# A change to a kernel

A Trainium2 kernel in raw Bass. Each change is traced through the code before it is run; then its result is given, and at the end why.

## The inputs

From the reference program:

~~~python
kernel_name = 'mk_adj_ffn_d2_adj_r2_13e86f'
~~~

The reference program's inputs, by name, type and shape:

~~~text
x: float32 [128, 128, 128]
adj: int32 [128, 128]
L0_gnn_W: float32 [128, 128]
L0_gnn_a: float32 [256, 1]
L0_ffn_gamma: float32 [128]
L0_ffn_beta: float32 [128]
L0_ffn_Wr: float32 [128, 8]
L0_ffn_br: float32 [8]
L0_ffn_W1: float32 [8, 128, 256]
L0_ffn_b1: float32 [8, 256]
L0_ffn_W2: float32 [8, 256, 128]
L0_ffn_b2: float32 [8, 128]
L1_gnn_W: float32 [128, 128]
L1_gnn_a: float32 [256, 1]
L1_ffn_router_w: float32 [32, 128]
L1_ffn_router_b: float32 [32]
L1_ffn_W1: float32 [32, 128, 32]
L1_ffn_b1: float32 [32, 32]
L1_ffn_W2: float32 [32, 32, 128]
L1_ffn_b2: float32 [32, 128]
~~~

## The kernel

This version passes the check below. Parts that the changes do not touch are left out, as marked.

~~~python
from contextlib import ExitStack
import concourse.bass as bass
from concourse import mybir
F32 = mybir.dt.float32
F32R = mybir.dt.float32r
BF16 = mybir.dt.bfloat16
I32 = mybir.dt.int32
U32 = mybir.dt.uint32
ALU = mybir.AluOpType
ACT = mybir.ActivationFunctionType
AX = mybir.AxisListType
P = 128
NGRAPH = 128
G = 4
T = G * P
NGROUP = NGRAPH // G
E0, H0 = 8, 256
C0 = H0 // P
E1, H1 = 32, 32
NCH = E1 * H1 // P
SLOTS = 8
assert E0 == SLOTS and NCH == SLOTS
EPS = 1e-5
SLOPE = (0.2, 0.01)
MASKED = -1e30
LAG = dict(A=0, a=1, B=2, C=3, D=4, E=5, e=6, F=7, M=8, O=9)
NITER = NGROUP + LAG["O"]
NTURN = NGROUP + LAG["F"] - LAG["C"]
FIRST = 12
class At:
    def __init__(self, j, p, lag, total=NGROUP):
        self.j, self.p, self.lag, self.total = j, p, lag, total
        self.n = 2 * j + (p - lag)
        self.fixed = isinstance(j, int)
    @property
    def par(self):
        return (self.p - self.lag) % 2
    @property
    def half(self):
        return self.j + (self.p - self.lag) // 2
    def live(self):
        return not self.fixed or 0 <= self.n < self.total
    def before(self, k):
        return At(self.j, self.p, self.lag + k, self.total)
    def count(self, per, k):
        if not self.fixed:
            return per * self.n + k
        if self.n < 0:
            return None
        return per * self.total if self.n >= self.total else per * self.n + k
def stages(j, p):
    at = {k: At(j, p, lag) for k, lag in LAG.items()}
    at["W"] = At(j, p, LAG["C"], NTURN)
    return at
def program(nc, x, adj, W_0, a_0, gamma, beta, Wr, br, W1_0, b1_0, W2_0, b2_0,
            W_1, a_1, rw, rb, W1_1, b1_1, W2_1, b2_1, out):
    ctx = ExitStack()
    with ctx:
        def sb(name, shape, dt=F32):
            return ctx.enter_context(nc.sbuf_tensor(name, shape, dt))
        def pb(name):
            return ctx.enter_context(nc.psum_tensor(name, [P, T], F32))
        sems = {}
        def sem(name):
            if name not in sems:
                sems[name] = ctx.enter_context(nc.semaphore(name))
            return sems[name]
        def after(eng, name, g, per=1, k=1):
            v = g.count(per, k)
            if v is not None:
                eng.wait_ge(sem(name), v)
        def settle():
            nc.vector.memset(spare[:, :], 0.0)
        WCOL = 3 * E1
        NWB = 4
        ident = sb("ident", [P, P])
        identb = sb("identb", [P, P], BF16)
        mask = [sb(f"mask{l}", [P, P], BF16) for l in range(2)]
        Wg = [sb(f"Wg{l}", [P, P + 1]) for l in range(2)]
        wa = sb("wa", [P, 2, 2])
        ones = sb("ones", [P, P])
        wa2rep = [sb(f"wa2rep{l}", [P, P]) for l in range(2)]
        gcol = sb("gcol", [P, 1])
        bcol = sb("bcol", [P, 1])
        b1col = sb("b1col", [P, E0 * C0])
        b1row = sb("b1row", [E0 * C0, P])
        wr_sb = sb("wr_sb", [P, E0])
        brow = sb("brow", [P, E0])
        rw_row = sb("rw_row", [E1, P])
        rwT = sb("rwT", [P, E1])
        rbrow = sb("rbrow", [P, E1])
        iota_i = sb("iota_i", [P, E1], I32)
        iota = sb("iota", [P, E1])
        spare = sb("spare", [P, 1])
        eps = sb("eps", [P, G])
        neghalf = sb("neghalf", [P, G])
        w1hi = sb("w1hi", [P, E0 * H0], F32R)
        w1lo = sb("w1lo", [P, E0 * H0], F32R)
        w2hi = sb("w2hi", [P, E0 * C0, P], F32R)
        w2lo = sb("w2lo", [P, E0 * C0, P], F32R)
        b2col = sb("b2col", [P, E0])
        b2row = sb("b2row", [E0, P])
        v1hi = sb("v1hi", [P, E1 * H1], F32R)
        v1lo = sb("v1lo", [P, E1 * H1], F32R)
        v2hi = sb("v2hi", [P, NCH, P], F32R)
        v2lo = sb("v2lo", [P, NCH, P], F32R)
        c2 = sb("c2", [64, P], F32R)
        sel = sb("sel", [WCOL, E1 * H1], F32R)
        x0 = [sb(f"x0_{p}", [P, G, P]) for p in range(2)]
        x0k = [sb(f"x0k_{p}", [P, G, P]) for p in range(2)]
        x1 = [sb(f"x1_{p}", [P, G, P]) for p in range(2)]
        x2 = [sb(f"x2_{p}", [P, G, P]) for p in range(2)]
        prT = {k: sb(f"prT{k}", [P, T]) for k in "BF"}
        st = {k: sb(f"st{k}", [P, G, 6]) for k in "ACEF"}
        mv = {k: sb(f"mv{k}", [P, G, 2]) for k in "ACEF"}
        ve = {k: sb(f"ve{k}", [P, G]) for k in "ACEF"}
        rs = {k: sb(f"rs{k}", [P, G]) for k in "ACEF"}
        v2t = sb("v2t", [P, 4, G])
        xn = {k: sb(f"xn{k}", [P, G, P]) for k in "AE"}
        xn["C"], xn["F"] = xn["A"], xn["E"]
        xnT = {k: sb(f"xnT{k}", [P, T]) for k in "ACEF"}
        hg = {k: [sb(f"hg{k}{p}", [P, G, P]) for p in range(2)] for k in "AE"}
        s1 = {k: sb(f"s1{k}", [P, G]) for k in "AE"}
        tt = {k: sb(f"tt{k}", [P, G, P]) for k in "AE"}
        em = {k: sb(f"em{k}", [P, G]) for k in "AE"}
        sc = {k: sb(f"sc{k}", [P, G, P]) for k in "AE"}
        pr = {k: sb(f"pr{k}", [P, G, P]) for k in "BF"}
        rsum = {k: sb(f"rsum{k}", [P, G]) for k in "BF"}
        rinv = {k: sb(f"rinv{k}", [P, G]) for k in "BF"}
        z = {k: sb(f"z{k}", [P, G, P]) for k in "BF"}
        zneg = sb("zneg", [P, G, P])
        xhi = {k: [sb(f"xhi{k}{p}", [P, T], F32R) for p in range(2)] for k in "CF"}
        xlo = {k: [sb(f"xlo{k}{p}", [P, T], F32R) for p in range(2)] for k in "CF"}
        lg = {"C": sb("lgC", [P, G, E0]), "F": sb("lgF", [P, G, E1])}
        top = {k: sb(f"top{k}", [P, G, 8]) for k in "CF"}
        idx = {k: sb(f"idx{k}", [P, G, 8], U32) for k in "CF"}
        idf = {k: sb(f"idf{k}", [P, G, 2]) for k in "CF"}
        dif = sb("dif", [P, G])
        th = sb("th", [P, G])
        w01 = sb("w01", [P, 2, G])
        oh2 = sb("oh2", [P, 2, G, E0])
        ohw = sb("ohw", [P, 2, G, E0])
        wb = [sb(f"wb{s}", [P, T]) for s in range(NWB)]
        x1n = sb("x1n", [P, G, P])
        wo = sb("wo", [P, G, P])
        woT = [sb(f"woT{p}", [WCOL, T], F32R) for p in range(2)]
        wT = sb("wT", [P, T])
        with ExitStack() as early:
            def raw(name, shape, dt=F32):
                return early.enter_context(nc.sbuf_tensor(name, shape, dt))
            v1raw = raw("v1raw", [P, E1 * H1])
            v2raw = raw("v2raw", [P, NCH, P])
            selraw = raw("selraw", [WCOL, E1 * H1])
            selhi = raw("selhi", [WCOL, E1 * H1], F32R)
            c2raw = raw("c2raw", [64, P])
            c2hi = raw("c2hi", [64, P], F32R)
            w1raw = raw("w1raw", [P, E0 * H0])
# ... lines 158 to 169 left out
        hhi = [[sb(f"hhi{s}{c}", [P, T], F32R) for c in range(C0)] for s in range(2)]
        hlo = [[sb(f"hlo{s}{c}", [P, T], F32R) for c in range(C0)] for s in range(2)]
        ym = [sb(f"ym{s}", [P, T]) for s in range(2)]
        acc = [sb(f"acc{p}", [P, T]) for p in range(2)]
        ZB = [pb("Z0"), pb("Z1")]
        YB = pb("Y")
        OB = pb("O")
        TP0 = pb("TP0")
        TP1 = pb("TP1")
        HB = pb("H")
        SB = pb("S")
        TPB = dict(A=TP0, B=TP0, C=TP0, E=TP1, F=TP1)
        def g4(t):
            return t[:, :].rearrange("p (g f) -> p g f", g=G)
        def each(body):
            def run(eng, before={}):
                for i in range(FIRST):
                    if i in before:
                        before[i]()
                    body(i // 2, i % 2)
                with eng.Fori(FIRST // 2, NGROUP // 2) as j:
                    for p in range(2):
                        body(j, p)
                for i in range(NGROUP, NITER):
                    body(i // 2, i % 2)
            return run
        def h3(k):
            return (HB if k == "A" else TP1)[:, 0:(G - 1) * (P + 1)].rearrange("p (g f) -> p g f", g=G - 1)
        def h4(k):
            n = "AE".index(k) * (P + 1)
            return TP0[:, n:n + P + 1]
        def half_bank(s, c):
            return ZB[(s + c) % 2]
        def chunk_bank(s):
            return ZB[s % 2]
        def l2_done(eng, g, s):
            if s >= 2:
                after(eng, "d_l2", g, E0, s - 1)
            else:
                after(eng, "d_l2", g.before(1), E0, E0 + s - 1)
        def m2_done(eng, g, s):
            if s >= 2:
                after(eng, "m_l2", g, NCH, s - 1)
            else:
                after(eng, "m_l2", g.before(1), NCH, NCH + s - 1)
        NGRAPHIN, NMIXIN, NMIX2IN = 5, 10, 4
        wrows = nc.dram_tensor("wrows", [2, E0, T], F32, kind="Internal").ap()
        xg = x.rearrange("(n g) t f -> n t g f", g=G)
        og = out.rearrange("(n g) t f -> n t g f", g=G)
        block = ctx.enter_context(nc.Block())
        @block.sync
        def _(sp):
            def graph_const(dst, src):
                sp.dma_start(dst, src).then_inc(sem("graph_in"), 16)
            def mix_const(dst, src):
                sp.dma_start(dst, src).then_inc(sem("mix_in"), 16)
            def mix2_const(dst, src):
                sp.dma_start(dst, src).then_inc(sem("mix2_in"), 16)
            graph_const(adj_i[:, :], adj)
            graph_const(Wg[0][:, 0:P], W_0)
            graph_const(Wg[1][:, 0:P], W_1)
            for l, a in enumerate((a_0, a_1)):
                graph_const(arow[:, l, :, :], a.rearrange("(o k f) u -> o k (f u)", o=1, k=2).broadcast_to([P, 2, P]))
            def load_first():
                mix_const(b1row[:, :], b1_0.rearrange("e (c p) -> (e c) p", c=C0))
                mix_const(b2row[:, :], b2_0)
                mix_const(rw_row[:, :], rw)
                mix_const(gcol[:, :], gamma.rearrange("(p u) -> p u", u=1))
                mix_const(bcol[:, :], beta.rearrange("(p u) -> p u", u=1))
                mix_const(wr_sb[:, :], Wr)
                mix_const(brow[:, :], br.rearrange("(u e) -> u e", u=1).broadcast_to([P, E0]))
                mix_const(rbrow[:, :], rb.rearrange("(u e) -> u e", u=1).broadcast_to([P, E1]))
                mix_const(w1raw[:, :].rearrange("p (e h) -> p e h", e=E0), W1_0.rearrange("e d h -> d e h"))
                mix_const(w2raw[:, :, :], W2_0.rearrange("e (c p) d -> p (e c) d", c=C0))
            def load_second():
                mix2_const(v1raw[:, :].rearrange("p (e h) -> p e h", e=E1), W1_1.rearrange("e d h -> d e h"))
                mix2_const(v2raw[:, :, :], W2_1.rearrange("(c q) h d -> (q h) c d", c=NCH))
                for r in range(2):
                    mix2_const(c2raw[32 * r:32 * r + 32, :], b2_1)
                for r in range(2):
                    sp.dma_start(selraw[32 * r:32 * r + 32, :].rearrange("e (f h) -> e f h", f=E1),
                                 b1_1.rearrange("e (u h) -> e u h", u=1).broadcast_to([E1, E1, H1])).then_inc(sem("b1_in"), 16)
            def load(g):
                if g.before(2).live():
                    sp.wait_ge(sem(f"kept{g.par}"), 16 * g.half)
                sp.dma_start(x0[g.par][:, :, :], xg[g.n]).then_inc(sem(f"x0_in{g.par}"), 16)
            def spread(g, e):
                if e == 0:
                    after(sp, "w_out", g, 16, 16)
                elif e >= NWB:
                    after(sp, "ym", g, E0, e - NWB + 1)
                elif e >= 2:
                    after(sp, "ym", g.before(1), E0, E0 + e - NWB + 1)
                sp.dma_start(wb[e % NWB][:, :], wrows[g.par, e:e + 1, :].broadcast_to([P, T])).then_inc(sem(f"wb_in{e % NWB}"), 16)
            @each
            def body(j, p):
                g = At(j, p, LAG["A"])
                if g.live():
                    load(g)
                D = At(j, p, LAG["D"])
                if D.live():
                    after(sp, "woT", At(j, p, LAG["D"], NTURN))
                    sp.dma_start(wrows[D.par, :, :], wT[WCOL:WCOL + E0, :]).then_inc(sem("w_out"), 16)
                    for e in range(NWB):
                        spread(D, e)
                g = At(j, p, LAG["a"])
                if g.live():
                    if g.before(2).live():
                        after(sp, "x1", g.before(2))
                    else:
                        after(sp, "xnA", g)
                    sp.dma_start(x0k[g.par][:, :, :], x0[g.par][:, :, :]).then_inc(sem(f"kept{g.par}"), 16)
                if D.live():
                    spread(D, NWB)
                g = At(j, p, LAG["O"])
                if g.live():
                    after(sp, "fin", g)
                    sp.dma_start(og[g.n], fin[g.par][:, :, :]).then_inc(sem(f"stored{g.par}"), 16)
                if D.live():
                    for e in range(NWB + 1, E0):
                        spread(D, e)
            body(sp, {3: load_first, 5: load_second})
            for p in range(2):
                sp.wait_ge(sem(f"stored{p}"), 16 * (NGROUP // 2))
        @block.gpsimd
        def _(pool):
            pool.memset(neghalf[:, :], -0.5)
            pool.memset(eps[:, :], EPS)
            pool.memset(ident[:, :], 0.0).then_inc(sem("zeroed"), 1)
            pool.wait_ge(sem("zeroed"), 1)
            pool.affine_select(out=ident[:, :], in_=ident[:, :], compare_op=ALU.not_equal, fill=1.0, base=0,
                               pattern=[[-1, P]], channel_multiplier=1).then_inc(sem("ident"), 1)
            pool.iota(iota_i[:, :], pattern=[[1, E1]], base=0, channel_multiplier=0).then_inc(sem("iota"), 1)
            def bias_rows():
                pool.wait_ge(sem("b1_in"), 32)
                pool.wait_ge(sem("masked"), 1)
                pool.wait_ge(sem("iota"), 1)
                for r in range(3):
                    if r:
                        pool.wait_ge(sem("sel_raw"), r)
                    part = selraw[32 * r:32 * r + 32, :].rearrange("e (f h) -> e f h", f=E1)
                    pool.affine_select(out=part, in_=part, compare_op=ALU.is_equal, fill=0.0, base=0,
                                       pattern=[[-1, E1], [0, H1]], channel_multiplier=1).then_inc(sem("sel_raw"), 1)
                pool.wait_ge(sem("sel_raw"), 3)
            def first_lo():
                pool.wait_ge(sem("w_hi"), 2)
                pool.tensor_tensor(w2lo[:, :, :], w2raw[:, :, :], w2hi[:, :, :].bitcast(F32),
                                   ALU.subtract).then_inc(sem("w2_lo"), 1)
            def second_lo():
                pool.wait_ge(sem("v_hi"), 1)
                pool.tensor_tensor(v1lo[:, :], v1raw[:, :], v1hi[:, :].bitcast(F32), ALU.subtract)
                pool.tensor_tensor(v2lo[:, :, :], v2raw[:, :, :], v2hi[:, :, :].bitcast(F32),
                                   ALU.subtract).then_inc(sem("v_lo"), 1)
            def rstd(k, g):
                after(pool, f"moments{k}", g)
                pool.tensor_tensor(ve[k][:, :], mv[k][:, :, 1], eps[:, :], ALU.add).then_inc(sem(f"var_eps{k}"), 1)
                after(pool, f"var_eps{k}", g)
                if k != "C":
                    after(pool, f"xn{k}", g.before(1))
                    pool.tensor_tensor(rs[k][:, :], ve[k][:, :], neghalf[:, :], ALU.pow).then_inc(sem(f"rstd{k}"), 1)
                    return
                c = [v2t[:, n, :] for n in range(4)]
                pool.tensor_tensor(c[0], ve[k][:, :], neghalf[:, :], ALU.pow).then_inc(sem("second"), 1)
                after(pool, "second", g, 5, 1)
                pool.tensor_tensor(c[1], c[0], c[0], ALU.mult).then_inc(sem("second"), 1)
                after(pool, "second", g, 5, 2)
                pool.tensor_tensor(c[2], c[1], mv[k][:, :, 1], ALU.mult).then_inc(sem("second"), 1)
                after(pool, "second", g, 5, 3)
                pool.tensor_tensor(c[1], c[2], eps[:, :], ALU.add).then_inc(sem("second"), 1)
                after(pool, "second", g, 5, 4)
                pool.tensor_tensor(c[3], c[1], neghalf[:, :], ALU.pow).then_inc(sem("second"), 1)
                after(pool, "second", g, 5, 5)
                after(pool, f"xn{k}", g.before(1))
                pool.tensor_tensor(rs[k][:, :], c[0], c[3], ALU.mult).then_inc(sem(f"rstd{k}"), 1)
            def round_rest(k, g):
                after(pool, f"xhi{k}", g)
                user, n = ("d_l1", E0 * C0) if k == "C" else ("m_l1", NCH)
                after(pool, user, g.before(2), n, n)
                pool.tensor_tensor(xlo[k][g.par][:, :], xnT[k][:, :], xhi[k][g.par][:, :].bitcast(F32),
                                   ALU.subtract).then_inc(sem(f"xlo{k}"), 1)
            @each
            def body(j, p):
                at = stages(j, p)
                for s in range(SLOTS):
                    g = at["D"]
                    if g.live():
                        after(pool, "hhi1", g, E0, s + 1)
                        l2_done(pool, g, s)
                        pool.tensor_tensor(hlo[s % 2][1][:, :], hid[s % 2][1][:, :], hhi[s % 2][1][:, :].bitcast(F32),
                                           ALU.subtract).then_inc(sem("hlo1"), 1)
                    for k, slot in (("C", 2), ("F", 4), ("E", 5)):
                        if s == slot and at[k].live():
                            rstd(k, at[k])
                    if s == 6 and at["F"].live():
                        round_rest("F", at["F"])
                    g, e = (at["D"].before(1), SLOTS - 1) if s == 0 else (at["D"], s - 1)
                    if g.live() and e >= 1:
                        after(pool, "ym", g, SLOTS, e + 1)
                        if e >= 2:
                            after(pool, "ysum", g, SLOTS - 1, e - 1)
                        to = acc[g.par]
                        pool.tensor_tensor(to[:, :], to[:, :], ym[e % 2][:, :], ALU.add).then_inc(sem("ysum"), 1)
                    if s == 0 and at["A"].live():
                        rstd("A", at["A"])
                    if s == 5 and at["a"].live():
                        g = at["a"]
                        after(pool, "rowmaxA", g)
                        pool.tensor_tensor(sc["A"][:, :, :], sc["A"][:, :, :], em["A"][:, :].unsqueeze(2).broadcast_to([P, G, P]),
                                           ALU.subtract).then_inc(sem("scoreA"), 1)
                    if s == 6 and at["C"].live():
                        round_rest("C", at["C"])
                    g = at["C"]
                    if s == 3 and g.live():
                        after(pool, "x1", g)
                        after(pool, "x2", g.before(2))
                        pool.tensor_tensor(x1[g.par][:, :, :], x1n[:, :, :], ones[:, :].unsqueeze(1).broadcast_to([P, G, P]),
                                           ALU.mult).then_inc(sem("x1c"), 1)
            body(pool, {4: first_lo, 6: bias_rows, 7: second_lo})
        @block.scalar
        def _(act):
            def xT_out(k, g):
                after(act, f"xn_ps{k}", g)
                if k in "AE":
                    after(act, f"s_ps{k}", g.before(1))
                else:
                    after(act, f"lg_ps{k}", g.before(1))
                    after(act, f"xlo{k}", g.before(1))
                if k == "C":
                    act.activation(xnT[k][:, :], TPB[k][:, :], ACT.Identity, scale=gcol[:, 0:1],
                                   bias=bcol[:, 0:1]).then_inc(sem(f"xnT{k}"), 1)
                else:
                    act.activation(xnT[k][:, :], TPB[k][:, :], ACT.Copy).then_inc(sem(f"xnT{k}"), 1)
            def round_rows(k, g):
                after(act, f"xnT{k}", g)
                user, n = ("d_l1", E0 * C0) if k == "C" else ("m_l1", NCH)
                after(act, user, g.before(2), n, n)
                act.activation(xhi[k][g.par][:, :], xnT[k][:, :], ACT.Copy).then_inc(sem(f"xhi{k}"), 1)
            def h_out(k, g):
                after(act, f"h_ps{k}", g)
                after(act, f"att_ps{'B' if k == 'A' else 'F'}", g.before(2))
                act.activation(hg[k][g.par][:, 0:G - 1, :], h3(k)[:, :, 0:P], ACT.Copy)
                act.activation(hg[k][g.par][:, G - 1, :], h4(k)[:, 0:P], ACT.Copy).then_inc(sem(f"h{k}"), 1)
            def prT_out(k, g):
                after(act, f"pr_ps{k}", g)
                after(act, f"att_ps{k}", g.before(1))
                act.activation(prT[k][:, :], TP1[:, :], ACT.Copy).then_inc(sem(f"prT{k}"), 1)
            def exps(at):
                for k, src in (("F", "E"), ("B", "A")):
                    g = at[k]
                    if g.live():
                        after(act, f"score{src}", g)
                        after(act, f"pr_ps{k}", g.before(1))
                        after(act, f"rsum{k}", g.before(1))
                        act.activation(pr[k][:, :, :], sc[src][:, :, :], ACT.Exp).then_inc(sem(f"pr{k}"), 1)
                g = at["C"]
                if g.live():
                    after(act, "zneg", g)
                    act.activation(zneg[:, :, :], zneg[:, :, :], ACT.Exp).then_inc(sem("eneg"), 1)
            @each
            def body(j, p):
                at = stages(j, p)
                for s in range(SLOTS):
                    g = at["D"]
                    if g.live():
                        for c in range(C0):
                            n = C0 * s + c
                            after(act, "d_l1", g, E0 * C0, n + 1)
                            if s >= 2:
                                after(act, f"hlo{c}", g, E0, s - 1)
                            else:
                                after(act, f"hlo{c}", g.before(1), E0, E0 + s - 1)
                            act.activation(hid[s % 2][c][:, :], half_bank(s, c)[:, :], ACT.Gelu,
# ... lines 442 to 451 left out
                    g = at["M"].before(1)
                    if s == 0 and g.live():
                        after(act, "m_l2", g, NCH, NCH)
                        after(act, "out_ps", g.before(1))
# ... lines 456 to 458 left out
                    if s == 1:
                        for k in "ae":
                            after(act, f"s1{k.upper()}", at[k])
                        for k in "ae":
                            if at[k].live():
                                h_out(k.upper(), at[k])
                    if s == 2 and at["A"].live():
                        xT_out("A", at["A"])
                    if s == 2 and at["F"].live():
                        prT_out("F", at["F"])
                    if s == 4:
# ... lines 470 to 473 left out
                    if s == 5:
                        if at["C"].live():
                            round_rows("C", at["C"])
                        if at["F"].live():
                            xT_out("F", at["F"])
                    if s == 6 and at["F"].live():
                        round_rows("F", at["F"])
                    if s == 6 and at["C"].live():
                        after(act, "dif", at["C"])
                        act.activation(th[:, :], dif[:, :], ACT.Tanh, scale=0.5).then_inc(sem("tanh"), 1)
# ... lines 484 to 495 left out
            def round_weights():
                act.wait_ge(sem("mix_in"), 16 * NMIXIN)
                act.activation(w1hi[:, :], w1raw[:, :], ACT.Copy).then_inc(sem("w_hi"), 1)
                act.activation(w2hi[:, :, :], w2raw[:, :, :], ACT.Copy).then_inc(sem("w_hi"), 1)
            def round_second():
                act.wait_ge(sem("mix2_in"), 16 * NMIX2IN)
                act.activation(v1hi[:, :], v1raw[:, :], ACT.Copy)
                act.activation(v2hi[:, :, :], v2raw[:, :, :], ACT.Copy).then_inc(sem("v_hi"), 1)
            def columns():
                act.wait_ge(sem("cols"), 1)
            body(act, {3: round_weights, 4: columns, 6: round_second})
        @block.vector
        def _(dve):
            steps = [0]
            def link(ins):
                steps[0] += 1
                ins.then_inc(sem("setup_v"), 1)
                dve.wait_ge(sem("setup_v"), steps[0])
# ... lines 514 to 521 left out
            for l in range(2):
                dve.tensor_scalar(mask[l][:, :], adj_m[:, l, :], -MASKED, None, ALU.mult)
            link(dve.reduce_sum(wa[:, :, :], wprod[:, :, :, :], AX.X))
            for l in range(2):
                dve.tensor_copy(Wg[l][:, P:P + 1], wa[:, l, 0:1])
                dve.tensor_scalar(wa2rep[l][:, :], ones[:, :], wa[:, l, 1:2], None, ALU.mult)
            dve.wait_ge(sem("ident"), 1)
            dve.tensor_copy(identb[:, :], ident[:, :]).then_inc(sem("graph_consts"), 1)
            def mask_rows():
                dve.memset(selraw[64:WCOL, :], MASKED).then_inc(sem("masked"), 1)
                dve.wait_ge(sem("iota"), 1)
                dve.tensor_copy(iota[:, :], iota_i[:, :])
            def columns():
                dve.wait_ge(sem("cols_ps"), 1)
                dve.tensor_copy(rwT[:, :], YB[:, 0:E1])
                dve.tensor_copy(b2col[:, :], YB[:, E1 + E0 * C0:E1 + E0 * C0 + E0])
                dve.tensor_copy(b1col[:, :], YB[:, E1:E1 + E0 * C0]).then_inc(sem("cols"), 1)
            def first_weights():
                dve.wait_ge(sem("w_hi"), 1)
                dve.tensor_tensor(w1lo[:, :], w1raw[:, :], w1hi[:, :].bitcast(F32), ALU.subtract).then_inc(sem("w1_lo"), 1)
                columns()
            def biases():
                dve.wait_ge(sem("sel_raw"), 3)
                dve.wait_ge(sem("mix2_in"), 16 * NMIX2IN)
                dve.tensor_copy(c2hi[:, :], c2raw[:, :])
                link(dve.tensor_copy(selhi[:, :], selraw[:, :]))
                dve.tensor_copy(c2[0:32, :], c2hi[0:32, :].bitcast(F32))
                dve.tensor_tensor(c2[32:64, :], c2raw[32:64, :], c2hi[32:64, :].bitcast(F32), ALU.subtract)
                dve.tensor_copy(sel[0:32, :], selhi[0:32, :].bitcast(F32))
                dve.tensor_tensor(sel[32:64, :], selraw[32:64, :], selhi[32:64, :].bitcast(F32), ALU.subtract)
                dve.tensor_copy(sel[64:WCOL, :], selhi[64:WCOL, :].bitcast(F32)).then_inc(sem("biases"), 1)
            def biases_and_weights():
                biases()
                dve.wait_ge(sem("v_lo"), 1)
            def stats(k, g, xin):
                for n in range(G):
                    last = dve.bn_stats(st[k][:, n, :], xin[:, n, :])
                last.then_inc(sem(f"stats{k}"), 1)
                after(dve, f"stats{k}", g)
                after(dve, f"rstd{k}", g.before(1))
                settle()
                for n in range(G):
                    last = dve.bn_aggr(mv[k][:, n, :], st[k][:, n, :])
                last.then_inc(sem(f"moments{k}"), 1)
            def norm(k, g, xin):
                after(dve, f"rstd{k}", g)
                after(dve, f"xn_ps{k}", g.before(1))
                for n in range(G):
                    last = dve.tensor_scalar(xn[k][:, n, :], xin[:, n, :], mv[k][:, n, 0:1], rs[k][:, n:n + 1],
                                             ALU.subtract, ALU.mult)
                last.then_inc(sem(f"xn{k}"), 1)
            def s1_out(k, g):
                after(dve, f"h_ps{k}", g)
                after(dve, f"raw{k}", g.before(1))
                dve.tensor_copy(s1[k][:, 0:G - 1], h3(k)[:, :, P])
                dve.tensor_copy(s1[k][:, G - 1:G], h4(k)[:, P:P + 1]).then_inc(sem(f"s1{k}"), 1)
            def raw_scores(k, g):
                after(dve, f"s1{k}", g)
                after(dve, f"s_ps{k}", g)
                after(dve, f"leaky{k}", g.before(1))
                dve.tensor_tensor(tt[k][:, :, :], g4(SB), s1[k][:, :].unsqueeze(2).broadcast_to([P, G, P]),
                                  ALU.add).then_inc(sem(f"raw{k}"), 1)
            def scores(k, g):
                l = "AE".index(k)
                after(dve, f"raw{k}", g)
                after(dve, f"pr{'B' if k == 'A' else 'F'}", g.before(1))
                dve.scalar_tensor_tensor(sc[k][:, :, :], tt[k][:, :, :], SLOPE[l], tt[k][:, :, :], ALU.mult,
                                         ALU.max).then_inc(sem(f"leaky{k}"), 1)
# ... lines 590 to 596 left out
            def row_sums(k, g):
                after(dve, f"pr{k}", g)
                dve.reduce_sum(rsum[k][:, :], pr[k][:, :, :], AX.X).then_inc(sem(f"rsum{k}"), 1)
                after(dve, f"rsum{k}", g)
                after(dve, f"z{k}", g.before(1))
                dve.reciprocal(rinv[k][:, :], rsum[k][:, :]).then_inc(sem(f"rinv{k}"), 1)
            def attended(k, g):
                after(dve, f"rinv{k}", g)
                after(dve, f"att_ps{k}", g)
                if k == "B":
                    after(dve, "x1a", g.before(1))
                dve.tensor_tensor(z[k][:, :, :], g4(HB), rinv[k][:, :].unsqueeze(2).broadcast_to([P, G, P]),
                                  ALU.mult).then_inc(sem(f"z{k}"), 1)
                after(dve, f"z{k}", g)
            def logits(k, g, bias, n):
                after(dve, f"lg_ps{k}", g)
                dve.tensor_tensor(lg[k][:, :, :], SB[:, 0:G * n].rearrange("p (g e) -> p g e", g=G),
                                  bias[:, :].unsqueeze(1).broadcast_to([P, G, n]), ALU.add).then_inc(sem(f"lg{k}"), 1)
                after(dve, f"lg{k}", g)
                settle()
# ... lines 617 to 627 left out
            def body(j, p):
                at = stages(j, p)
                A, B, C, D, E, F, M, O, W = (at[k] for k in "ABCDEFMOW")
                for s in range(SLOTS):
                    if s == 5 and F.live():
                        after(dve, "xn_psE", E.before(1))
                        norm("F", F, x3[F.par])
                    if s == 5 and at["a"].live():
                        scores("A", at["a"])
                    if s == 7 and E.live():
                        after(dve, "xn_psF", F)
                        norm("E", E, x2[E.par])
                    if s == 1:
                        after(dve, "h_psE", at["e"])
                        for k in "ae":
                            if at[k].live():
                                s1_out(k.upper(), at[k])
                        if at["a"].live():
                            raw_scores("A", at["a"])
                    if D.live():
                        after(dve, "hhi0", D, E0, s + 1)
                        l2_done(dve, D, s)
                        dve.tensor_tensor(hlo[s % 2][0][:, :], hid[s % 2][0][:, :], hhi[s % 2][0][:, :].bitcast(F32),
                                          ALU.subtract).then_inc(sem("hlo0"), 1)
                    if M.live():
                        after(dve, "relu", M, NCH, s + 1)
                        m2_done(dve, M, s)
                        dve.scalar_tensor_tensor(rlo[s % 2][:, :], chunk_bank(s)[:, :], 0.0,
                                                 rhi[s % 2][:, :].bitcast(F32), ALU.max,
                                                 ALU.subtract).then_inc(sem("rlo"), 1)
                    g, e = (D.before(1), SLOTS - 1) if s == 0 else (D, s - 1)
                    if g.live():
                        after(dve, "d_l2", g, E0, e + 1)
                        after(dve, f"wb_in{e % NWB}", g, 32, 16 * (e // NWB + 1))
                        if e == 0:
                            after(dve, "y_ps", g.before(2))
                            to = acc[g.par]
                        else:
                            to = ym[e % 2]
                            if e >= 3:
                                after(dve, "ysum", g, SLOTS - 1, e - 2)
                            else:
                                after(dve, "ysum", g.before(1), SLOTS - 1, SLOTS - 1 + min(e - 2, 0))
                        dve.scalar_tensor_tensor(to[:, :], YB[:, :], b2col[:, e:e + 1], wb[e % NWB][:, :], ALU.add,
                                                 ALU.mult).then_inc(sem("ym"), 1)
                    if s == 0 and A.live():
                        dve.wait_ge(sem(f"x0_in{A.par}"), 16 * (A.half + 1))
                        stats("A", A, x0[A.par])
                        after(dve, "xn_psC", C.before(1))
                        norm("A", A, x0[A.par])
                    if s == 1:
                        if at["e"].live():
                            raw_scores("E", at["e"])
                        if C.live():
                            after(dve, "x1c", C.before(1))
                            dve.wait_ge(sem(f"kept{C.par}"), 16 * (C.half + 1))
                            dve.scalar_tensor_tensor(x1n[:, :, :], z["B"][:, :, :], 0.0, x0k[C.par][:, :, :], ALU.max,
                                                     ALU.add).then_inc(sem("x1a"), 1)
                            after(dve, "x1a", C)
                            after(dve, "eneg", C)
                            dve.scalar_tensor_tensor(x1n[:, :, :], zneg[:, :, :], 1.0, x1n[:, :, :],
                                                     ALU.subtract, ALU.add).then_inc(sem("x1"), 1)
                            after(dve, "x1", C)
                            stats("C", C, x1n)
                    if s == 2:
                        if F.live():
                            row_sums("F", F)
                        if B.live():
                            row_sums("B", B)
                        if O.live():
                            after(dve, "out_ps", O)
                            if O.before(2).live():
                                dve.wait_ge(sem(f"stored{O.par}"), 16 * O.half)
                            dve.tensor_tensor(fin[O.par][:, :, :], g4(TP0), x3[O.par][:, :, :], ALU.add).then_inc(sem("fin"), 1)
                    if s == 3:
                        if F.live():
                            attended("F", F)
                            after(dve, "fin", F.before(2))
                            dve.scalar_tensor_tensor(x3[F.par][:, :, :], z["F"][:, :, :], 0.0, x2[F.par][:, :, :], ALU.max,
                                                     ALU.add).then_inc(sem("x3"), 1)
                        if C.live():
                            after(dve, "xn_psA", A)
                            norm("C", C, x1n)
                        if E.live():
                            after(dve, "y_ps", E)
                            after(dve, "x3", E.before(2))
                            dve.tensor_tensor(x2[E.par][:, :, :], g4(TP0), x1[E.par][:, :, :], ALU.add).then_inc(sem("x2"), 1)
                        if F.live():
                            after(dve, "x3", F)
                            stats("F", F, x3[F.par])
                    if s == 4:
                        if E.live():
                            after(dve, "x2", E)
                            stats("E", E, x2[E.par])
                    if s == 5:
                        if C.live():
                            logits("C", C, brow, E0)
                            after(dve, "tanh", C.before(1))
                            dve.tensor_tensor(dif[:, :], top["C"][:, :, 0], top["C"][:, :, 1], ALU.subtract).then_inc(sem("dif"), 1)
                            after(dve, "idfC", C)
                            for n in range(2):
                                dve.tensor_tensor(oh2[:, n, :, :], iota[:, 0:E0].unsqueeze(1).broadcast_to([P, G, E0]),
                                                  idf["C"][:, :, n:n + 1].broadcast_to([P, G, E0]),
                                                  ALU.is_equal).then_inc(sem("oh2"), 1)
                    if s == 6:
                        if F.live():
# ... lines 734 to 736 left out
                            for r in range(3):
                                op = ALU.not_equal if r == 2 else ALU.is_equal
                                last = dve.tensor_tensor(wo[:, :, r * E1:(r + 1) * E1],
                                                         iota[:, :].unsqueeze(1).broadcast_to([P, G, E1]),
                                                         idf["F"][:, :, 0:1].broadcast_to([P, G, E1]), op)
                            last.then_inc(sem("ohc"), 1)
                        if C.live():
                            after(dve, "tanh", C)
                            dve.tensor_scalar(w01[:, 0, :], th[:, :], 0.5, 0.5, ALU.mult, ALU.add)
                            dve.tensor_scalar(w01[:, 1, :], th[:, :], -0.5, 0.5, ALU.mult, ALU.add).then_inc(sem("w01"), 1)
                            after(dve, "w01", C)
                            after(dve, "oh2", C, 2, 2)
# ... lines 749 to 753 left out
                            dve.tensor_tensor(wo[:, :, WCOL:WCOL + E0], ohw[:, 0, :, :], ohw[:, 1, :, :],
                                              ALU.add).then_inc(sem("wcat"), 1)
                    if s == 7:
                        if B.live():
                            attended("B", B)
                            after(dve, "x1", B.before(1))
                            dve.tensor_scalar(zneg[:, :, :], z["B"][:, :, :], 0.0, None, ALU.min).then_inc(sem("zneg"), 1)
                        if at["e"].live():
                            scores("E", at["e"])
            body(dve, {1: mask_rows, 4: first_weights, 7: biases_and_weights})
        @block.tensor
        def _(pe):
            pe.wait_ge(sem("ident"), 1)
            pe.wait_ge(sem("graph_consts"), 1)
            def columns():
                pe.wait_ge(sem("mix_in"), 16 * NMIXIN)
                pe.transpose(YB[:, 0:E1], rw_row[:, :], ident[0:E1, 0:E1])
                pe.transpose(YB[:, E1:E1 + E0 * C0], b1row[:, :], ident[0:E0 * C0, 0:E0 * C0])
                pe.transpose(YB[:, E1 + E0 * C0:E1 + E0 * C0 + E0], b2row[:, :],
                             ident[0:E0, 0:E0]).then_inc(sem("cols_ps"), 1)
            def weights():
                columns()
                pe.wait_ge(sem("cols"), 1)
                pe.wait_ge(sem("w1_lo"), 1)
                pe.wait_ge(sem("w2_lo"), 1)
            def second_weights():
                pe.wait_ge(sem("biases"), 1)
                pe.wait_ge(sem("v_lo"), 1)
            def turn(bank, src, done, n=P):
                for q in range(G):
                    last = pe.transpose(bank[0:n, q * P:(q + 1) * P], src[:, q, :], ident[:, :])
                last.then_inc(sem(done), 1)
            def rows(k, g):
                after(pe, f"xn{k}", g)
                turn(TPB[k], xn[k], f"xn_ps{k}")
            def front_h(k, g):
                l = "AE".index(k)
                after(pe, f"xnT{k}", g)
                for q in range(G):
                    to = h3(k)[:, q, :] if q < G - 1 else h4(k)
                    last = pe.matmul(to, xnT[k][:, q * P:(q + 1) * P], Wg[l][:, :], start=(q in (0, G - 1)),
                                     stop=(q >= G - 2), skip_group_check=True)
                last.then_inc(sem(f"h_ps{k}"), 1)
            def front_s(k, g):
                l = "AE".index(k)
                pe.matmul(SB[:, :], wa2rep[l][:, :], xnT[k][:, :], start=True, stop=False)
                pe.matmul(g4(SB), identb[:, :], mask[l][:, :].unsqueeze(1).broadcast_to([P, G, P]), start=False,
                          stop=True).then_inc(sem(f"s_ps{k}"), 1)
            def attend(k, src, g):
                after(pe, f"prT{k}", g)
                for q in range(G):
                    last = pe.matmul(HB[:, q * P:(q + 1) * P], prT[k][:, q * P:(q + 1) * P], hg[src][g.par][:, q, 0:P],
                                     start=(q == 0), stop=(q == G - 1), skip_group_check=True)
                last.then_inc(sem(f"att_ps{k}"), 1)
            def route(k, g, w, n):
                after(pe, f"xnT{k}", g)
                for q in range(G):
                    last = pe.matmul(SB[:, q * n:(q + 1) * n], xnT[k][:, q * P:(q + 1) * P], w[:, :],
                                     start=(q == 0), stop=(q == G - 1), skip_group_check=True)
                last.then_inc(sem(f"lg_ps{k}"), 1)
            @each
            def body(j, p):
                at = stages(j, p)
                A, B, C, D, E, F, M, O, W = (at[k] for k in "ABCDEFMOW")
                def split(out_, w_hi, w_lo, k, g, stop, done):
                    hi, lo = xhi[k][g.par], xlo[k][g.par]
                    pe.matmul(out_[:, :], w_hi, hi[:, :], start=True, stop=False)
                    pe.matmul(out_[:, :], w_lo, hi[:, :], start=False, stop=False)
                    last = pe.matmul(out_[:, :], w_hi, lo[:, :], start=False, stop=stop)
                    if stop:
                        last.then_inc(sem(done), 1)
                def first_layer(s, c):
                    n = C0 * s + c
                    if c == 0:
                        after(pe, "gelu", D, E0 * C0, C0 * s)
                    else:
                        after(pe, "rlo", M, NCH, s)
                    w = slice(n * P, (n + 1) * P)
                    split(half_bank(s, c), w1hi[:, w], w1lo[:, w], "C", D, True, "d_l1")
                def second_layer(g, e):
                    if e == 0:
                        after(pe, "ym", g.before(1), E0, E0)
                    else:
                        after(pe, "ym", g, E0, e)
                    for c in range(C0):
# ... lines 839 to 853 left out
                def free(bank, n):
                    for m, (name, g) in enumerate(users[bank]):
                        after(pe, name, g if m < n else g.before(1))
                def second_chunk(g, c):
                    if c == 0:
                        after(pe, "oT", g.before(1))
                    after(pe, "rlo", g, NCH, c + 1)
                    pe.matmul(OB[:, :], v2hi[:, c, :], rhi[c % 2][:, :], start=(c == 0), stop=False)
                    pe.matmul(OB[:, :], v2lo[:, c, :], rhi[c % 2][:, :], start=False, stop=False)
                    last = pe.matmul(OB[:, :], v2hi[:, c, :], rlo[c % 2][:, :], start=False, stop=False)
                    if c == NCH - 1:
                        last = pe.matmul(OB[:, :], c2[:, :], woT[g.par][0:2 * E1, :], start=False, stop=True)
                    last.then_inc(sem("m_l2"), 1)
                for s in range(SLOTS):
                    if D.live():
# ... lines 869 to 871 left out
                        first_layer(s, 1)
                    chunk = (M.before(1), NCH - 1) if s == 0 else (M, s - 1)
                    if chunk[0].live() and D.live():
                        second_chunk(*chunk)
                    if s == 1:
# ... lines 877 to 890 left out
                    if M.live():
# ... lines 892 to 894 left out
                        if D.live():
                            after(pe, "gelu", D, E0 * C0, C0 * s + 1)
                        else:
                            after(pe, "gelu", D.before(1), E0 * C0, E0 * C0)
                        after(pe, "rlo", M, NCH, max(s - 1, 0))
                        w = slice(s * P, (s + 1) * P)
                        zb = chunk_bank(s)
                        split(zb, v1hi[:, w], v1lo[:, w], "F", M, False, None)
                        pe.matmul(zb[:, :], sel[:, w], woT[M.par][0:WCOL, :], start=False, stop=True).then_inc(sem("m_l1"), 1)
                    if chunk[0].live() and not D.live():
                        second_chunk(*chunk)
                    g, e = (D.before(1), SLOTS - 1) if s == 0 else (D, s - 1)
                    if g.live():
                        second_layer(g, e)
                    if s == 1 and at["e"].live():
                        free("S", 1)
                        front_s("E", at["e"])
                    if s == 1 and A.live():
                        free("TP0", 2)
                        rows("A", A)
                    if s == 2:
                        if F.live():
# ... lines 917 to 935 left out
                    if s == 4:
                        if C.live():
                            free("TP0", 5)
                            rows("C", C)
                        if B.live():
                            free("TP1", 2)
                            after(pe, "prB", B)
                            turn(TP1, pr["B"], "pr_psB")
                    if s == 5:
                        if F.live():
                            free("TP1", 3)
                            rows("F", F)
                        if C.live():
                            free("S", 2)
# ... lines 950 to 957 left out
                    if s == 7:
                        if E.live():
                            free("TP1", 4)
                            rows("E", E)
                        if W.live():
                            free("TP0", 6)
# ... lines 964 to 967 left out
_INS = ["x", "adj", "L0_gnn_W", "L0_gnn_a", "L0_ffn_gamma", "L0_ffn_beta", "L0_ffn_Wr", "L0_ffn_br", "L0_ffn_W1",
        "L0_ffn_b1", "L0_ffn_W2", "L0_ffn_b2", "L1_gnn_W", "L1_gnn_a", "L1_ffn_router_w", "L1_ffn_router_b",
        "L1_ffn_W1", "L1_ffn_b1", "L1_ffn_W2", "L1_ffn_b2"]
def kernel(**inputs):
# ... lines 972 to 976 left out
    for name in _INS:
        a = np.ascontiguousarray(inputs[name])
        arrays[f"in_{name}"] = a
        args.append(nc.dram_tensor(f"in_{name}", a.shape, mybir.dt.from_np(a.dtype), kind="ExternalInput").ap())
    o = nc.dram_tensor("out", [NGRAPH, P, P], F32, kind="ExternalOutput").ap()
# ... lines 982 to 985 left out
~~~

## The check

Each version is built for the chip and then run in the instruction-level simulator with its race detector on. The run must end, and the outputs must be finite and agree with the reference within bounds. A version can fail by a data race, a semaphore race, a deadlock, NaN or inf, wrong values, a read of memory that it has not written, or a refusal by the build. The simulator fills memory that was never written with NaN and refuses most reads of bytes that still belong to an earlier tile. The race detector takes semaphore waits and drains, with what follows from them, as order. Queue order serves between TensorE's matmuls and transposes, except in the row-tile case below; on another engine it does not order a compute instruction's write after an earlier compute instruction's read, whatever the distance. It also counts as data races, when nothing orders them, two engines on one PSUM bank and 32-partition quadrant, reads included; two matmuls from different row tiles of one tiling mode into one bank and quadrant; and two Pool instructions in which different Q7 cores both read or both write the same 16 partitions, the cores being counted from each operand's start partition. A wait on an engine's compute instruction covers its earlier compute instructions. Most reads of SBUF or PSUM bytes last written under another tensor's name are refused, padding included.

## Change 1, to the kernel above

~~~diff
--- before.py
+++ after.py
@@ -107,6 +107,9 @@
         c2 = sb("c2", [64, P], F32R)
         sel = sb("sel", [WCOL, E1 * H1], F32R)
         x0 = [sb(f"x0_{p}", [P, G, P]) for p in range(2)]
+        row = [sb(f"row_{p}", [P, G], U32) for p in range(2)]
+        step = sb("step", [P, G], U32)
+        fetched = sb("fetched", [P, G])
         x0k = [sb(f"x0k_{p}", [P, G, P]) for p in range(2)]
         x1 = [sb(f"x1_{p}", [P, G, P]) for p in range(2)]
         x2 = [sb(f"x2_{p}", [P, G, P]) for p in range(2)]
@@ -214,6 +217,7 @@
                 after(eng, "m_l2", g.before(1), NCH, NCH + s - 1)
         NGRAPHIN, NMIXIN, NMIX2IN = 5, 10, 4
         wrows = nc.dram_tensor("wrows", [2, E0, T], F32, kind="Internal").ap()
+        xrows = x.rearrange("n t f -> (n t) f")
         xg = x.rearrange("(n g) t f -> n t g f", g=G)
         og = out.rearrange("(n g) t f -> n t g f", g=G)
         block = ctx.enter_context(nc.Block())
@@ -251,7 +255,7 @@
                                  b1_1.rearrange("e (u h) -> e u h", u=1).broadcast_to([E1, E1, H1])).then_inc(sem("b1_in"), 16)
             def load(g):
                 if g.before(2).live():
-                    sp.wait_ge(sem(f"kept{g.par}"), 16 * g.half)
+                    after(sp, "xnA", g.before(2))
                 sp.dma_start(x0[g.par][:, :, :], xg[g.n]).then_inc(sem(f"x0_in{g.par}"), 16)
             def spread(g, e):
                 if e == 0:
@@ -272,13 +276,6 @@
                     sp.dma_start(wrows[D.par, :, :], wT[WCOL:WCOL + E0, :]).then_inc(sem("w_out"), 16)
                     for e in range(NWB):
                         spread(D, e)
-                g = At(j, p, LAG["a"])
-                if g.live():
-                    if g.before(2).live():
-                        after(sp, "x1", g.before(2))
-                    else:
-                        after(sp, "xnA", g)
-                    sp.dma_start(x0k[g.par][:, :, :], x0[g.par][:, :, :]).then_inc(sem(f"kept{g.par}"), 16)
                 if D.live():
                     spread(D, NWB)
                 g = At(j, p, LAG["O"])
@@ -300,6 +297,22 @@
             pool.affine_select(out=ident[:, :], in_=ident[:, :], compare_op=ALU.not_equal, fill=1.0, base=0,
                                pattern=[[-1, P]], channel_multiplier=1).then_inc(sem("ident"), 1)
             pool.iota(iota_i[:, :], pattern=[[1, E1]], base=0, channel_multiplier=0).then_inc(sem("iota"), 1)
+            pool.memset(step[:, :], 2 * T)
+            for p in range(2):
+                pool.iota(row[p][:, :], pattern=[[P, G]], base=p * T, channel_multiplier=1).then_inc(sem(f"rows{p}"), 1)
+            def fetch(g):
+                if g.before(2).live():
+                    pool.wait_ge(sem(f"kept{g.par}"), 16 * G * g.half)
+                    after(pool, "x1", g.before(2))
+                    pool.tensor_tensor(row[g.par][:, :], row[g.par][:, :], step[:, :],
+                                       ALU.add).then_inc(sem(f"rows{g.par}"), 1)
+                pool.wait_ge(sem(f"rows{g.par}"), g.half + 1)
+                pool.tensor_tensor(fetched[:, :], neghalf[:, :], eps[:, :], ALU.add)
+                for q in range(G):
+                    pool.indirect_dma_start(out=x0k[g.par][:, q, :], out_offset=None, in_=xrows[:, :],
+                                            in_offset=bass.IndirectOffsetOnAxis(ap=row[g.par][:, q:q + 1], axis=0),
+                                            engine_sem=sem("fetch")).then_inc(sem(f"kept{g.par}"), 16)
+                after(pool, "fetch", g, G, G)
             def bias_rows():
                 pool.wait_ge(sem("b1_in"), 32)
                 pool.wait_ge(sem("masked"), 1)
@@ -371,6 +384,8 @@
                         pool.tensor_tensor(to[:, :], to[:, :], ym[e % 2][:, :], ALU.add).then_inc(sem("ysum"), 1)
                     if s == 0 and at["A"].live():
                         rstd("A", at["A"])
+                    if s == 3 and at["a"].live():
+                        fetch(at["a"])
                     if s == 5 and at["a"].live():
                         g = at["a"]
                         after(pool, "rowmaxA", g)
@@ -680,7 +695,7 @@
                             raw_scores("E", at["e"])
                         if C.live():
                             after(dve, "x1c", C.before(1))
-                            dve.wait_ge(sem(f"kept{C.par}"), 16 * (C.half + 1))
+                            dve.wait_ge(sem(f"kept{C.par}"), 16 * G * (C.half + 1))
                             dve.scalar_tensor_tensor(x1n[:, :, :], z["B"][:, :, :], 0.0, x0k[C.par][:, :, :], ALU.max,
                                                      ALU.add).then_inc(sem("x1a"), 1)
                             after(dve, "x1a", C)
~~~

### Trace

1. Hunks, in order.
 - Tensors: `row` (two [P, 4] U32), `step` ([P, 4] U32), `fetched` ([P, 4] F32). These add 64 bytes of data per partition in SBUF.
 - `xrows`: the DRAM input viewed as (n t) rows of 128 floats.
 - SP `load`: the wait before rewriting `x0` moves from `kept{par}` to `xnA` of group n-2.
 - SP body: the `x0` to `x0k` copy is removed with its waits on `x1` of n-2 or `xnA`.
 - Pool setup: a memset of `step`, two iotas into `row`, semaphores `rows0` and `rows1`, and the function `fetch`.
 - Pool body: `fetch(at["a"])` at s == 3.
 - Vector: the `kept` wait grows by a factor G = 4.
 Lines of `body`, `kernel`, `logits`, `scores` and `second_layer` are partly left out.

2. Space. The data grow by 64 bytes per partition, and the total cannot be formed because the buffers allocated after `early` are partly left out. The printed buffers give no reason to expect so small a growth to break it.

3. Do the indices name the right rows? `pool.iota(row[p][:, :], pattern=[[P, G]], base=p * T, channel_multiplier=1)` gives 512p + 128q + partition. Group n holds rows 512n + 128q + t, which is what `xg[g.n]` with layout t g f places at partition t, slot q. With n = 2*half + par, the start is 512*par + 1024*half, and `step` is 2 * T = 1024.
 - n = 0 and n = 1: no add; bases 0 and 512.
 - n = 2: one add, base 1024. n = 17: half 8, eight adds, 512 + 8192 = 8704 = 17*512.
 - n = 31: fifteen adds, 512 + 15360 = 15872; the last row is 15872 + 384 + 127 = 16383, the last of 128*128 rows.
 The add has both inputs and output U32; the Trainium skill's GPSIMD page gives an exact 32-bit integer add for that form, and the values are small anyway. In bounds and correct.

4. Does the loop keep parity and half straight? `a` has lag 1. At i = 12, j = 6, p = 0: par = 1, half = 5, n = 11. At i = 13, p = 1: par 0, half 6, n = 12. The tail turn i = 32 gives n = 31, par 1, half 15; at i = 33, n = 32 is not live. Inside the Fori, `g.before(2).live()` is true, and n is 11 or more there, so the branch agrees with the count. Each parity gets 16 fetches.

5. Are `step` and the first `row` values written before they are read? The memset of `step` has no increment of its own. It precedes both iotas on Pool, and `pool.wait_ge(sem(f"rows{g.par}"), g.half + 1)` at half 0 waits for an iota, which covers the memset. The first add comes at half 1, after that. `neghalf` and `eps` precede `zeroed`, which Pool waits on. Every byte is written under its own name.

6. Can the add overwrite indices that a gather still needs? Before it stands `pool.wait_ge(sem(f"kept{g.par}"), 16 * G * g.half)`. At half 1 this is 64, the full count of the four earlier gathers on that parity; at half 15 it is 960. Completed gathers have consumed their offsets. After the add, the `rows` wait of half + 1 (2 at half 1, 16 at half 15) lets the gather see the new values. The adds are the only later increments of `rows`, so only one sequence can meet the wait.

7. Four gathers share one `kept` semaphore. The Trainium skill's DMA page warns that a partial count does not tell which transfer landed. Vector waits for `16 * G * (C.half + 1)`: 64 at half 0 and 1024 at half 15. No gather of the next half may be issued until Pool has seen the previous full count, so only all four of that half can supply the total. The value 1024 is no new height: `wb_in` receives 32 per group over 32 groups, also 1024. No mixed increments meet a wait.

8. Can a gather overwrite `x0k` while Vector reads it? Group n-2 is read by the first `x1n` instruction, whose result is followed by the increment of `x1`. Pool waits with `after(pool, "x1", g.before(2))`, value n-1, which includes that read. The preceding write to the same buffer is covered by the `kept` wait. Closed on both counts.

9. Does that Pool wait form a cycle? `a` on group n shares a turn with C on group n-2. Vector issues that `x1` at s == 1; Pool waits at s == 3, just ahead of its existing `after(pool, "x1", g)` for the same group in the same slot. Only the fetch itself stands between them. Vector's `kept` wait there concerns n-2, fetched two turns earlier. Its `x1c` wait is for the previous turn. In the first two fetches no `x1` wait occurs. No circular dependency appears.

10. `fetched` is written every time by an unread `tensor_tensor`. Are successive writes ordered? Between them stands `after(pool, "fetch", g, G, G)`: 4 after n = 0, 128 after n = 31, one per gather through `engine_sem`. A wait on later Pool work covers the earlier add. All its operands start at partition 0, as do `row` and `step`, so each core keeps its own 16 partitions.

11. Is the gather legal where it is issued? The DMA page assigns indirect DMA to GPSIMD. Source is DRAM, destination an SBUF [P, 128] slice with contiguous 512-byte rows, offset a [P, 1] slice on axis 0, and no dtype is cast. All 128 indices differ and are only read from.

12. Is `x0` still protected? With the copy gone, its printed readers are `stats("A", ...)` and `norm("A", ...)`, both Vector. `last.then_inc(sem(f"xn{k}"), 1)` ends the second, and `after(sp, "xnA", g.before(2))` needs n-1 such increments: for n = 2 it is 1, for n = 31 it is 30. That covers both reads and the prior `x0_in` wait.

13. Did SP's removed `x1` wait carry order for others? Next comes `spread(D, 4)`, with its own `ym` wait of 1 for that group. `spread` at e = 0 and 1 rests on `woT`, which follows Vector's `wcat` at s == 6, after `ym` of e = 4 and 5 of the previous group. Those at e = 2 and 3 wait `ym` of the previous group at 7 and 8. The store waits on `fin`. `wrows` reuse follows from `ym` waits of the previous group. Nothing printed leaned on the removed wait.

14. Weighing. No place leads to a failure. The riskiest new access is the in-place rewrite of `row` and the reuse of `x0k` under gathers; both close with the `kept` wait of 64*half plus the `x1` wait. Remaining doubt lies in how the builder treats the indirect DMA and the U32 memset. The forecast is that it passes.

Verdict before the run: it passes the check (chance of passing: 83 in 100).

### Result

The version failed with a data race.

~~~text
RaceCondition: Serialization hazard (Pool instruction with Q7 core 2 reading SBUF partitions 32-47 then Pool instruction with Q7 core 0 reading SBUF partitions 32-47): the earlier instruction completes at semaphore $129 >= 128 and engine Pool has only waited for $129 >= 64 when the current instruction issues; two Q7 cores both reading, or both writing, the same 16 SBUF partitions at the same time can corrupt data and hang the Pool engine (seen on trn2 hardware). Make the Pool engine wait for the earlier instruction's completion before it issues the current one.
Earlier instruction:
I-603 :  PL DMACopy out=[dt.float32@x0k_1_set+384:[[512, 128], [1, 128]]] in=[dt.float32@in_x_set:[[128, 16384], [1, 128]], dt.uint32@row_1_set+3:[[4, 128], [1, 1]], R[Pool_last_index_601]] queue=qPoolDynamic mode=Copy oob_is_err=True cce_op=AluOpType.bypass single_packet=False ant_dge_precooked=False  update:S[kept1]+=16 update:S[fetch]++1
Current instruction:
I-734 :  PL TensorScalarAffineSelect wait:S[sel_raw]>=1 out=[dt.float32@selraw_set+32768:[[1024, 32], [1, 1024]]] in=[R[Pool_zero], dt.float32@selraw_set+32768:[[1024, 32], [1, 1024]]] base=0 pattern=[[-1, 32], [0, 32]] channel_multiplier=1 compare_op=AluOpType.is_equal fill_value=nan  update:S[sel_raw]++1
~~~

## Trying a fix

I-603 is a gather of `fetch`: destination `x0k_1` at +384 and offset `row_1` at +3 mean q = 3 on parity 1. Its completion at `kept1` >= 128 makes it half 1, group 3. It reads its offsets from partition 0, so core 2 takes partitions 32-47. I-734 is the r = 1 `affine_select` in `bias_rows`; `selraw` +32768 is row 32, which core 0 takes. `bias_rows` runs before turn 6, after groups 3 and 4 were fetched. Pool had waited only for `kept1` >= 64; the `fetch` wait on `engine_sem` does not count as the gather's completion. The added gathers set this off. The repair must supply 128 on `kept1` and, for group 4, 192 on `kept0`, once, before the shifted selects, whose r = 2 pass has the same slip. Other Pool operands start at partition 0.

~~~diff
--- before.py
+++ after.py
@@ -316,4 +316,6 @@
             def bias_rows():
                 pool.wait_ge(sem("b1_in"), 32)
+                pool.wait_ge(sem("kept0"), 16 * G * 3)
+                pool.wait_ge(sem("kept1"), 16 * G * 2)
                 pool.wait_ge(sem("masked"), 1)
                 pool.wait_ge(sem("iota"), 1)
~~~

Before turn 6 the gathers of groups 0, 2 and 4 bring `kept0` to 192, and those of 1 and 3 bring `kept1` to 128. Both counts are already issued, so neither wait can deadlock, and later increments follow the waits. Every gather is then complete before a select starts at partition 32 or 64, and the existing `sel_raw` wait for 3 protects the next gather. No space is added. The remaining risk is a fault that this one hid in later turns. Chance of passing: 88 in 100.

The patched version passed the check.

The run confirms that the two waits remove the reported race and that no other fault showed; the patched version was not run on a chip. They cure the fault by full completion and keep the whole change. They give up the overlap of unfinished gathers with the r = 0 select, which starts at partition 0 and did not need them. Neither wait was tested alone. No further place to mend shows in the printed Pool code.

## Why change 1 failed

The deciding rule stands in the check's text: two Pool instructions race when different Q7 cores both read the same 16 partitions, the cores being counted from each operand's start partition. A gather's offsets are such a read, and it ends for the detector at the gather's DMA semaphore. Before the change no Pool DMA existed, and the `sel_raw` waits covered Pool's earlier compute work.

The hazard is real on trn2, but whether a reached `fetch` count already means the offset reads are over is settled by neither the code nor the message, so harm in this run is unclear.

The trace in hindsight. The false step is 14, "No place leads to a failure." The gap behind it is in step 10: "All its operands start at partition 0, as do `row` and `step`, so each core keeps its own 16 partitions." That holds for the added operands, but the step did not compare them with the Pool instructions already there. `bias_rows`, called by `body(pool, {4: first_lo, 6: bias_rows, 7: second_lo})`, starts operands at partitions 32 and 64.

Steps 6 and 7 had the right counts, but asked only who overwrites `row` and who reads `x0k`, not which later Pool instruction shares partitions with an unfinished gather. Step 11 tested the gather's legality and not its index read by core. Listing the waits up to i = 6 would have shown 64 of 128 on `kept1`, and likewise 128 of 192 on `kept0`. The message names only the first pair; the patched version waits for both, and no run shows whether the check would have reported the second.

To carry over. When a change adds indirect DMAs on Pool, list each later Pool instruction whose operands start at another partition, setup code between loop turns included. Where it and a gather would have different cores both reading, or both writing, the same 16 partitions, check that Pool has waited for that gather's full completion count before it.
